# A change to a kernel

A Trainium2 kernel in raw Bass. Each change is traced through the code before it is run; then its result is given, and at the end why.

## The inputs

From the reference program:

~~~python
kernel_name = 'mk_audio_tower_d1_tok_audfeat768_r4_b19ad9'
~~~

The reference program's inputs, by name, type and shape:

~~~text
x: float32 [32, 125, 192]
L0_tok_w: float32 [192, 1]
L0_tok_b: float32 [1]
L0_attn_w_qkv: float32 [576, 192]
L0_attn_b_qkv: float32 [576]
L0_attn_w_proj: float32 [192, 192]
L0_attn_b_proj: float32 [192]
L0_attn_sw_qkv: float32 [576]
L0_attn_sw_proj: float32 [192]
L0_attn_s_a1: float32 [1]
L0_attn_s_attn: float32 [1]
L0_attn_s_a2: float32 [1]
L0_attn_s_a3: float32 [1]
L0_ffn_scale: float32 [192]
L0_ffn_gate_w: float32 [16, 192]
L0_ffn_gate_b: float32 [16]
L0_ffn_w1: float32 [16, 192, 384]
L0_ffn_b1: float32 [16, 384]
L0_ffn_w2: float32 [16, 192, 192]
L0_ffn_b2: float32 [16, 192]
~~~

## The kernel

This version passes the check below. Parts that the changes do not touch are left out, as marked.

~~~python
from contextlib import ExitStack
import numpy as np
import concourse.bass as bass
from concourse import mybir
ALU = mybir.AluOpType
ACT = mybir.ActivationFunctionType
AX = mybir.AxisListType.X
F32 = mybir.dt.float32
F16 = mybir.dt.float16
BF16 = mybir.dt.bfloat16
I8 = mybir.dt.int8
I16 = mybir.dt.int16
I32 = mybir.dt.int32
U16 = mybir.dt.uint16
B, N, C = 32, 125, 192
KEEP = 88
H, DH = 12, 16
E, FF = 16, 192
T = B * KEEP
TT = T // 128
NQ = B // 4
NT = 3 * NQ
MAIN = 96
# ... lines 24 to 33 stand in the diff
RATIO_M = float(np.float32((4.0 / 3.0) * (1.0 - 2.0 ** -9) * (1.0 + 2.0 ** -20))) * 2.0 ** 112
def audio_tower(nc, x, tok_w, tok_b, w_qkv, b_qkv, w_proj, b_proj, sw_qkv, sw_proj, s_a1, s_attn,
                s_a2, s_a3, ffn_scale, gate_w, gate_b, w1, b1, w2, b2, out):
    ctx = ExitStack()
    with ctx:
# ... lines 39 to 42 left out
        def sem(name):
            return ctx.enter_context(nc.semaphore(name))
        out_rows = out.rearrange("b n c -> (b n) c")
        base_dram = nc.dram_tensor("base_rows", (T, C), F32, kind="Internal").ap()
        arena = sb("arena", [128, B * C], F32)
        used = [0]
        def carve(shape, dt, size):
            count = int(np.prod(shape)) * size
            words = (count + 3) // 4
            view = arena[:, used[0]:used[0] + words].bitcast(dt) if dt != F32 else arena[:, used[0]:used[0] + words]
            used[0] += words
            if len(shape) == 2:
                return view.rearrange("p (a b) -> p a b", a=shape[0])
            if len(shape) == 3:
                return view.rearrange("p (a b c) -> p a b c", a=shape[0], b=shape[1])
            return view
# ... lines 59 to 70 left out
        w1s = sb("w1s", [128, 4, E, 2 * FF], F16)
        w2s = sb("w2s", [128, 4, E, C], F16)
        tT = sb("tT", [128, 3, T], F16)
        tE = sb("tE", [128, T], F16)
        fwT = sb("fwT", [MAIN, T], F16)
# ... lines 76 to 100 left out
        idh = sb("idh", [128, 128], F16)
# ... lines 102 to 127 left out
        b2s = sb("b2s", [MAIN, C], F16)
        stage_in = [stage, tT[:, :, :].rearrange("p a b -> p (a b)").bitcast(F32)[:, 0:3072].rearrange("p (e x) -> p e x", e=2)]
        w_nat = tE[0:MAIN, :].bitcast(F32)[:, 0:6 * C].rearrange("p (j c) -> p j c", j=6)
        wp_nat = fwT[:, :].bitcast(F32)[:, 0:2 * C].rearrange("p (j c) -> p j c", j=2)
        w_i8 = fwT[:, :].bitcast(I8)[:, 1536:1536 + 6 * C].rearrange("p (j c) -> p j c", j=6)
        wp_i8 = fwT[:, :].bitcast(I8)[:, 2688:2688 + 2 * C].rearrange("p (j c) -> p j c", j=2)
        w_wide = pTs[0:MAIN, :, :].rearrange("p a b -> p (a b)").bitcast(F16).rearrange("p (j c) -> p j c", j=6)
        wp_wide = S_w[0:MAIN, :, :].rearrange("p a b -> p (a b)").bitcast(BF16)[:, 0:768].rearrange("p (j h d) -> p j h d", j=2, h=H)
        junk = [buf[0:N, :, :].rearrange("p a b -> p (a b)")[:, C * i:C * i + C] for buf in (S_sq, S_e) for i in range(5)]
        diag = [buf[0:N, :, :].rearrange("p a b -> p (a b)").bitcast(F32)[:, 0:4 * N].rearrange("p (b n) -> p b n", b=4)
                for buf in (S_g, S_rho, S_rb, S_ratio)]
# ... lines 139 to 152 stand in the diff
        tw = pTs[:, :, :].rearrange("p a b -> p (a b)")[:, 0:3 * 2 * C].bitcast(F16).rearrange("p (i c) -> p i c", i=3)
        used[0] = 0
        based = [carve([3, C], F32, 4) for _ in range(2)]
        flat = stage[:, :, :].rearrange("p a b -> p (a b)")
        offs = [0]
        def cut(width):
            offs[0] += TT * width
            return flat[:, offs[0] - TT * width:offs[0]].rearrange("p (t w) -> p t w", t=TT)
        gates, marked = cut(E + 8), cut(E + 8)
        best, keep4 = cut(8), cut(8)
        fw, fw2, fwq = cut(E), cut(E), cut(E)
# ... lines 164 to 167 left out
        pS = pb("pS", [128, 4, 512], F32)
        pP = pb("pP", [128, 2, 1024], BF16)
        pO = pb("pO", [128, 512], F32)
        pX = pb("pX", [128, 512], F32)
# ... lines 172 to 174 left out
        xsel_ps = [pS[:, 2 * i:2 * i + 2, :].rearrange("p b (t c) -> p (b t) c", t=2)[:, 0:3, 0:C] for i in range(2)]
        bc_ps = [pO[:, 0:4 * N].rearrange("p (b n) -> p b n", b=4), pX[:, 0:4 * N].rearrange("p (b n) -> p b n", b=4)]
        wT_ps = [pP[:, i, :].bitcast(F16) for i in range(2)]
        wpT_ps = pS[:, 3, :].bitcast(BF16)[:, 0:HC * C].rearrange("p (c n) -> p c n", c=HC)
        xT_ps = pX[:, 0:C].bitcast(F16).rearrange("p (k n) -> p k n", k=3)
        v_ps = pX[0:MAIN, 0:2 * C].rearrange("p (b c) -> p b c", b=2)
        first_ps = [pX] + [pS[:, j, :] for j in range(4)] + [pO]
        v_first = [bank[0:MAIN, 0:2 * C].rearrange("p (b c) -> p b c", b=2) for bank in (pX, pS[:, 0, :])]
# ... lines 183 to 191 stand in the diff
            norm1 high1 low1 pool_steps xT_tail xr_filled xr_drained qk_cast v_8 v_cast
            scores_ready u_ready max_ready w_ready g_ready rho_ready pow_ready sq_ready e_ready
            sum_ready sum1_ready ln_ready y_ready ratio_ready rb_ready p_ready pT_ready pTs_ready o_ready
            o8_ready oq_ready proj_ready pr_a pr_b resid stats2
            dve_chain root2 var2 ssq2 base_ready base_saved norm2 scaled2 high2 low2 tT_filled tT_drained te_copied coeffs
# ... lines 197 to 209 stand in the diff
            return kf[:, col:col + 1]
        def low_halves(eng, pairs, full, done):
            eng.tensor_tensor(pairs[:, :, C:256], full[:, :, CA:C], pairs[:, :, CA:C], ALU.subtract).then_inc(done, 1)
            eng.tensor_tensor(pairs[:, :, 256:384], full[:, :, 0:CA], pairs[:, :, 0:CA], ALU.subtract).then_inc(done, 1)
        def tile_slots(eng, slot):
            for st in range(3):
                slot(st, st, st // 3)
            with eng.Fori(0, 2) as i:
                for st in range(3, 9):
# ... lines 219 to 232 stand in the diff
            def small(dst, src):
                sp.dma_start(dst, src, allow_slow_non_contiguous=True).then_inc(s["small_loaded"], 16)
            sp.dma_start(wtok[:, :], tok_w.rearrange("c o -> o c").partition_broadcast(N) if False else
                         tok_w.rearrange("c o -> (o c)").partition_broadcast(N)).then_inc(s["tok_loaded"], 16)
            for g in range(4):
                sp.dma_start(x_in[:, 8 * g:8 * g + 8, :],
# ... lines 239 to 241 left out
            sp.dma_start(w_nat, w_qkv.rearrange("(j p) c -> p j c", p=MAIN)).then_inc(s["nat_loaded"], 16)
            sp.dma_start(wp_nat, w_proj.rearrange("(j p) c -> p j c", p=MAIN)).then_inc(s["nat_loaded"], 16)
# ... lines 244 to 250 left out
            sp.wait_ge(s["pads_zeroed"], 2)
# ... lines 252 to 255 left out
            sp.wait_ge(s["extra_zero"], 1)
            gT = gate_w.rearrange("e c -> c e")
            for dst, src in ((extra[:, 0:E], gT[0:CA]), (extra[0:CB, E:2 * E], gT[CA:C]),
# ... lines 259 to 263 left out
                sp.dma_start(dst, src, allow_slow_non_contiguous=True).then_inc(s["extra_loaded"], 16)
            def load_pair(r, e):
                st, two = stage_in[r], bass.ds(e, 2)
                loads = [(st[:, :, 0:384], w1[two, 0:CA, :]), (st[:, :, 768:960], w2[two, 0:CA, :])]
                for p in (0, 64):
                    loads += [(st[p:p + CB, :, 384:768], w1[two, CA:C, :]), (st[p:p + CB, :, 960:1152], w2[two, CA:C, :])]
                for dst, src in loads:
                    sp.dma_start(dst, src.rearrange("e k f -> k e f")).then_inc(stage_loaded[r], 16)
                for p in (64, 96):
                    sp.dma_start(st[p:p + 1, :, 1152:1536], b1[two, :].unsqueeze(0)).then_inc(stage_loaded[r], 16)
            sp.wait_ge(s["zeroed"], 7)
            for r in range(2):
# ... lines 276 to 282 stand in the diff
                sp.wait_ge(s["base_ready"], 3 * (q + 1))
                row = 4 * KEEP * q
                sp.dma_start(base_dram[row:row + 3 * KEEP].rearrange("(i p) c -> p i c", p=KEEP),
                             based[r][0:KEEP, :, :]).then_inc(base_saved[r], 16)
                row += 3 * KEEP
                sp.dma_start(base_dram[row:row + 64].rearrange("(i p) c -> p i c", p=TAIL),
                             based[r][MAIN:128, 0:2, :]).then_inc(base_saved[r], 16)
                sp.dma_start(base_dram[row + 64:row + KEEP],
# ... lines 291 to 312 stand in the diff
            pool.memset(qkB[:, :], 0.0).then_inc(s["pads_zeroed"], 1)
            pool.memset(extra[:, :], 0.0).then_inc(s["extra_zero"], 1)
            for t in (idf, idh, idb):
# ... lines 316 to 326 left out
            for t in (WA, WD, stage[:, :, 1152:1536], stage_in[1][:, :, 1152:1536], vq[0], vq[1], wp_wide):
                pool.memset(t[tuple([slice(None)] * len(t.shape))], 0.0).then_inc(s["zeroed"], 1)
            def low_extra():
                pool.wait_ge(s["extra_high"], 4)
                for done, (dst, a, b) in enumerate(((gws[:, 1, :], extra[:, 0:E], gws[:, 0, :]),
                                                    (gws[0:CB, 3, :], extra[0:CB, E:2 * E], gws[0:CB, 2, :]),
                                                    (gws[96:128, 3, :], extra[96:128, 2 * E:3 * E], gws[96:128, 3, :]),
# ... lines 334 to 349 stand in the diff
                for j in range(4):
                    b = 4 * g + j
                    pool.wait_ge(s["ranked"], b + 1)
# ... lines 353 to 373 left out
            def settled():
                pool.sem_inc(s["pool_steps"], 1)
# ... lines 376 to 391 left out
            def slot(st, n, q):
                i, rn = st % 3, (st // 3 + 1) % 2
                if 2 <= st <= NT + 1:
                    pool.wait_ge(s["o8_ready"], n - 1)
                    if st >= 3:
                        pool.wait_ge(s["proj_ready"], n - 2)
                    settled()
                    pool.tensor_copy(oq[:, :], o8[:, :]).then_inc(s["oq_ready"], 1)
                if st == 22:
                    pool.wait_ge(s["nat8"], 8)
                    pool.wait_ge(s["oq_ready"], n - 1)
                    pool.memset(tE[64:128, :], 0.0).then_inc(s["te_ones"], 1)
                    for m, p in enumerate((64, 96)):
                        pool.wait_ge(s["te_ones"], m + 1)
# ... lines 406 to 413 stand in the diff
                    if i == 2:
                        cast_v(q + 1, rn, 0)
                        cast_v(q + 1, rn, 1)
                if i == 2 and st // 3 + 2 < NQ:
                    low_x(q + 2)
            tile_slots(pool, slot)
            for q in range(NQ):
                pool.wait_ge(s["scaled2"], q + 1)
                pool.wait_ge(s["high2"], q + 1)
                low_halves(pool, tw, ts_, s["low2"])
            pool.wait_ge(s["te_ones"], 3)
# ... lines 425 to 430 stand in the diff
            act.wait_ge(s["nat8"], 8)
            act.activation(w_wide[:, :, 0:C], w_i8, ACT.Copy).then_inc(s["nat_wide"], 1)
            act.activation(w_wide[:, :, C:256], w_i8[:, :, CA:C], ACT.Copy).then_inc(s["nat_wide"], 1)
            for j in range(2):
                act.activation(wp_wide[:, j, :, 0:DH], wp_i8[:, j, :].rearrange("p (h d) -> p h d", d=DH),
                               ACT.Copy).then_inc(s["nat_wide"], 1)
            act.wait_ge(s["wt_ps"], 3)
            for dst, src in ((WA, wT_ps[0]), (WD, wT_ps[1])):
                act.activation(dst[:, 0:768].rearrange("p (g d) -> p g d", d=32)[:, :, 0:DH],
                               src[:, 0:2 * C].rearrange("p (g d) -> p g d", d=DH), ACT.Copy).then_inc(s["wt_done"], 1)
                act.activation(dst[:, 768:768 + C], src[:, 2 * C:3 * C], ACT.Copy).then_inc(s["wt_done"], 1)
            act.activation(WpT[:, :, :], wpT_ps, ACT.Copy).then_inc(s["wt_done"], 1)
            def high_extra():
                act.wait_ge(s["extra_scaled"], 1)
                for dst, src in ((gws[:, 0, :], extra[:, 0:E]), (gws[:, 2, :], extra[:, E:2 * E]),
                                 (gws[64:128, 3, :], extra[64:128, 2 * E:3 * E]), (b2s[:, :], extra[0:MAIN, 3 * E:])):
# ... lines 447 to 462 stand in the diff
                if q == 0:
                    high_extra()
                if q == 1:
                    st = stage_in[0]
                    act.wait_ge(s["consts"], 1)
                    act.wait_ge(stage_loaded[0], 128)
                    act.activation(st[64:128, :, 1152:1344], st[64:128, :, 1152:1344], ACT.Copy, scale=WS)
                    act.activation(st[64:128, :, 1344:1536], st[64:128, :, 1344:1536], ACT.Identity, scale=WS,
                                   bias=one_ws[64:128, :]).then_inc(s["bias_scaled"], 1)
                    act.activation(st[:, :, 0:1152], st[:, :, 0:1152], ACT.Copy, scale=WS).then_inc(s["stage_scaled"], 1)
# ... lines 473 to 477 left out
            def high_x(q):
                act.wait_ge(s["norm1"], 3 * q + 3)
                act.activation(xw[:, :, 0:C], xn[:, :, :], ACT.Copy).then_inc(s["high1"], 1)
# ... lines 481 to 486 left out
            def quant_scores(n):
                act.wait_ge(s["scores_ready"], n + 1)
                act.activation(u_all, s_all, ACT.Identity, scale=k(K_UQ)).then_inc(s["u_ready"], 1)
# ... lines 490 to 495 left out
            def slot(st, n, q):
# ... lines 497 to 506 left out
                if 2 <= st <= NT + 1:
# ... lines 508 to 510 left out
                    act.activation(o8[:, :], pO[:, 0:384], ACT.Identity, scale=k(K_CO)).then_inc(s["o8_ready"], 1)
# ... lines 512 to 542 left out
                if st < NT:
                    act.wait_ge(s["ln_ready"], n + 1)
                    act.activation(S_sq[:, :, :], S_sq[:, :, :], ACT.Exp, scale=-1.0).then_inc(s["y_ready"], 1)
# ... lines 546 to 550 left out
            def base_rows(q):
                r = q % 2
                act.wait_ge(s["coeffs"], 1)
                if q >= 2:
                    act.wait_ge(base_saved[r], 48 * (q // 2))
# ... lines 556 to 559 left out
            def last_rows(q):
                act.wait_ge(s["tT_drained"], 6 * q + 6)
                act.activation(tE[0:CB, 4 * KEEP * q:4 * KEEP * (q + 1)], tT[0:CB, 2, 4 * KEEP * q:4 * KEEP * (q + 1)],
                               ACT.Copy).then_inc(s["te_copied"], 1)
            for q in range(NQ):
# ... lines 565 to 567 left out
                act.activation(tw[:, :, 0:C], ts_[:, :, :], ACT.Copy).then_inc(s["high2"], 1)
# ... lines 569 to 578 left out
            for col in (0, 64):
                act.activation(fwide[:, :, col:col + E], fw2[:, :, :], ACT.Copy).then_inc(s["fw_high"], 1)
            for g in range(3):
                act.wait_ge(s["fwT_filled"], g + 1)
# ... lines 583 to 606 stand in the diff
            def link(ins):
                chain[0] += 1
                ins.then_inc(s["dve_chain"], 1)
                dve.wait_ge(s["dve_chain"], chain[0])
# ... lines 611 to 620 left out
            dve.tensor_scalar(scoreb[:, :], score[:, :], sc[0:N, 0:1], None, ALU.add).then_inc(s["score_ready"], 1)
# ... lines 622 to 731 left out
            def slot(st, n, q):
# ... lines 733 to 780 left out
                if st < NT:
                    dve.wait_ge(s["g_ready"], n + 1)
                    dve.wait_ge(s["sq_ready"], n)
                    dve.scalar_tensor_tensor(S_rho[:, :, :], S_g[:, :, :], k(K_X), S_w[:, :, :], ALU.mult,
                                             ALU.subtract).then_inc(s["rho_ready"], 1)
                    dve.wait_ge(s["e_ready"], n)
                    dve.tensor_scalar(S_pow[:, :, :], S_g[:, :, :], 127.0, 128.0, ALU.add, ALU.mult).then_inc(s["pow_ready"], 1)
# ... lines 788 to 792 left out
                if st >= 3:
                    dve.wait_ge(s["pr_b"], n - 2)
                    dve.scalar_tensor_tensor(xsel[:, m, :], pr8[:, :], sc[:, 4:5], xsel[:, m, :], ALU.mult,
                                             ALU.add).then_inc(s["resid"], 1)
# ... lines 797 to 803 left out
                if st < NT:
# ... lines 805 to 812 left out
                    dve.tensor_reduce(esum[:, :], S_e[:, :, :], AX, ALU.add).then_inc(s["sum_ready"], 1)
# ... lines 814 to 818 left out
            for n in range(NT):
                ins = dve.bn_aggr(mv2[:, n, :], stb[:, n, :])
            link(ins)
            mean, var = mv2[:, :, 0], mv2[:, :, 1]
            dve.tensor_scalar(rs[:, 0, :], var, LN_EPS, None, ALU.add).then_inc(s["var2"], 1)
# ... lines 824 to 827 left out
            dve.tensor_scalar(rs[:, 3, :], rs[:, 3, :], LN_EPS, None, ALU.add).then_inc(s["ssq2"], 1)
            dve.wait_ge(s["root2"], 2)
            link(dve.reciprocal(rs[:, 5, :], rs[:, 4, :]))
# ... lines 831 to 837 stand in the diff
                    dve.wait_ge(s["tT_filled"], n + 1)
                    at = 4 * KEEP * q + KEEP * i
                    dve.tensor_copy(tT[:, :, at:at + KEEP], tT_ps[n % 2][:, :, 0:KEEP]).then_inc(s["tT_drained"], 1)
                    at = 4 * KEEP * q + 3 * KEEP + TAIL * i
                    m = min(TAIL, KEEP - TAIL * i)
                    dve.tensor_copy(tT[:, :, at:at + m], tT_ps[n % 2][:, :, MAIN:MAIN + m]).then_inc(s["tT_drained"], 1)
            for q in range(NQ):
# ... lines 845 to 855 left out
                                  ALU.mult).then_inc(s["scaled2"], 1)
                if q:
                    evac_tT(q - 1)
# ... lines 859 to 865 stand in the diff
            dve.tensor_scalar(gates[:, :, 0:E], gate_psum, 1.0 / (XS * WS), None, ALU.mult).then_inc(s["gates_ready"], 1)
            dve.wait_ge(s["gates_ready"], 1)
            for t in range(TT):
                ins = dve.max(best[:, t, :], gates[:, t, 0:E])
            ins.then_inc(s["best_ready"], 1)
# ... lines 871 to 874 left out
            for t in range(TT):
                ins = dve.match_replace(out=marked[:, t, :], in_to_replace=keep4[:, t, :], in_values=gates[:, t, :],
                                        imm_value=POS)
            ins.then_inc(s["marked_ready"], 1)
            dve.tensor_tensor(fw[:, :, :], gates[:, :, 0:E], best[:, :, 0:1].broadcast_to([128, TT, E]),
                              ALU.subtract).then_inc(s["gsub"], 1)
            dve.wait_ge(s["marked_ready"], 1)
            link(dve.tensor_scalar(fwq[:, :, :], marked[:, :, 0:E], POS, None, ALU.is_equal))
            dve.wait_ge(s["gexp"], 1)
            link(dve.tensor_tensor(fw[:, :, :], fw2[:, :, :], fwq[:, :, :], ALU.mult))
            link(dve.tensor_reduce(fsum[:, :], fw[:, :, :], AX, ALU.add))
# ... lines 886 to 935 stand in the diff
            def gather(g):
                pe.wait_ge(s["picked"], 4 * g + 4)
                if g >= 2:
                    pe.wait_ge(s["evac_x"], g - 1)
                for i in range(3):
                    pe.matmul(xsel_ps[g % 2][0:MAIN, i, :], pick[g % 2][:, i, :], x_in[:, 4 * g + i, :],
                              start=True, stop=True)
                    ins = pe.matmul(xsel_ps[g % 2][MAIN:128, i, :], pick[g % 2][:, 3, TAIL * i:TAIL * i + TAIL],
                                    x_in[:, 4 * g + 3, :], start=True, stop=True)
                ins.then_inc(s["gathered"], 1)
            for g in range(NQ):
# ... lines 947 to 952 left out
                if g == 1:
                    pe.wait_ge(s["nat_wide"], 4)
                    for kind in range(2):
                        for j in range(6):
                            ins = pe.transpose(wT_ps[kind][:, MAIN * j:MAIN * j + MAIN],
                                               w_wide[:, j, 128 * kind:128 * kind + 128], idh[0:MAIN, 0:MAIN])
                        ins.then_inc(s["wt_ps"], 1)
                    for c in range(HC):
                        for j in range(2):
                            ins = pe.transpose(wpT_ps[:, c, MAIN * j:MAIN * j + MAIN],
                                               wp_wide[:, j, 4 * c:4 * c + 4, :].rearrange("p h d -> p (h d)"), idb[0:MAIN, 0:MAIN])
                    ins.then_inc(s["wt_ps"], 1)
# ... lines 965 to 970 left out
            pe.wait_ge(s["evac_x"], NQ)
            pe.wait_ge(s["ranked"], B)
            def transpose_x(q, i):
                pe.wait_ge(s["xr_drained"], 11 * q + i)
                src = xw[:, i, :]
                pe.transpose(xT_ps[:, 0, :], src[:, 0:CA], idh[:, :])
                pe.transpose(xT_ps[:, 1, :], src[:, 256:384], idh[:, :])
                pe.transpose(xT_ps[:, 2, :], src[:, CA:CA + 128], idh[:, :]).then_inc(s["xr_filled"], 1)
            def project_qk(q, c, bank=pX):
                pe.wait_ge(s["xr_drained"], 11 * q + (3 + c) if bank is pX else 3)
                pe.wait_ge(s["xT_tail"], 3 * q + 3)
                for kind, W in enumerate((WA, WA, WD)):
                    ins = pe.matmul(bank[:, 0:384], W[:, 128 * c:128 * c + 128], xT[:, kind, :],
                                    start=kind == 0, stop=kind == 2)
                ins.then_inc(s["xr_filled"], 1)
            def project_v(q, h, bank=v_ps):
                pe.wait_ge(s["xr_drained"], 11 * q + (9 + h) if bank is v_ps else 9)
                for b in range(2):
                    i = 2 * h + b
                    for kind, W in enumerate((WA, WA, WD)):
                        ins = pe.matmul(bank[:, b, :], xT[:, kind, MAIN * i:MAIN * i + MAIN], W[:, 768:768 + C], start=kind == 0, stop=kind == 2)
                ins.then_inc(s["xr_filled"], 1)
            def scores(n, Q, i, r):
                pe.wait_ge(s["qk_cast"], 6 * Q + 6)
                pe.wait_ge(s["u_ready"], n)
                for c in range(HC):
                    for rows, at, m, b in ((slice(0, MAIN), MAIN * i, MAIN, i),
                                           (slice(MAIN, 128), 3 * MAIN + TAIL * i, TAIL, 3)):
                        for j in range(4):
                            blk = slice(32 * j, 32 * j + 32)
                            ins = pe.matmul(pS[rows, j, KEEP * c:KEEP * c + KEEP], qT[r][blk, c, at:at + m],
# ... lines 1002 to 1013 left out
            def slot(st, n, q):
# ... lines 1015 to 1029 left out
                if 1 <= st <= NT:
# ... lines 1031 to 1033 left out
                    for h in range(8):
                        ins = pe.transpose(pP[0:KEEP, 0, 128 * h:128 * h + 128], S_p[:, h, :].bitcast(BF16), idb[:, :])
# ... lines 1036 to 1038 left out
                    for h in range(8, 12):
                        ins = pe.transpose(pP[0:KEEP, 1, 128 * (h - 8):128 * (h - 8) + 128], S_p[:, h, :].bitcast(BF16),
# ... lines 1041 to 1048 left out
                if 2 <= st <= NT + 1:
# ... lines 1050 to 1053 left out
                    for c in range(HC):
                        ins = pe.matmul(proj_ps, oq[:, 128 * c:128 * c + 128], WpT[:, c, :],
                                        start=c == 0, stop=c == HC - 1)
                    ins.then_inc(s["proj_ready"], 1)
                if 1 <= st <= NT:
# ... lines 1059 to 1064 left out
                    for c in range(HC):
                        for j in range(4):
                            for b, lo, hi in ((ip, 0, MAIN), (3, MAIN, 128)):
                                ins = pe.matmul(pO[32 * j:32 * j + 32, 128 * c + lo:128 * c + hi],
                                                vq[rp][0:KEEP, b, 4 * c + j, :], pTs[0:KEEP, 3 * j + c, lo:hi],
                                                start=True, stop=True)
                    ins.then_inc(s["o_ready"], 1)
# ... lines 1072 to 1075 left out
            pe.wait_ge(s["xr_drained"], 11 * NQ)
            for q in range(NQ):
                pe.wait_ge(s["low2"], 2 * q + 2)
                for i in range(3):
# ... lines 1080 to 1082 left out
                    src, dst = tw[:, i, :], tT_ps[n % 2]
                    pe.transpose(dst[:, 0, :], src[:, 0:CA], idh[:, :])
                    pe.transpose(dst[:, 1, :], src[:, 256:384], idh[:, :])
                    pe.transpose(dst[:, 2, :], src[:, CA:CA + 128], idh[:, :]).then_inc(s["tT_filled"], 1)
            pe.wait_ge(s["te_copied"], NQ)
# ... lines 1088 to 1090 left out
            for t in range(TT):
                cols = slice(128 * t, 128 * t + 128)
                for n, (lhs, kind) in enumerate(((tT[:, 0, cols], 0), (tT[:, 0, cols], 1), (tT[:, 1, cols], 0),
                                                 (tT[:, 2, cols], 2), (tE[:, cols], 3))):
                    ins = pe.matmul(gate_psum[:, t, :], lhs, gws[:, kind, :], start=n == 0, stop=n == 4)
            ins.then_inc(s["gate_filled"], 1)
            def transpose_weights():
                pe.wait_ge(s["fw_low"], 1)
                for t in range(TT):
                    if t == 16:
                        pe.wait_ge(s["fwT_ready"], 1)
                    ins = pe.transpose(fwT_psum[t // 8][:, 128 * (t % 8):128 * (t % 8) + 128], fwide[:, t, :], idh[:, :])
# ... lines 1103 to 1155 stand in the diff
_OUTS = [((B, KEEP, C), 'float32')]
def kernel(**inputs):
    import numpy as _np
# ... lines 1159 to 1174 left out
~~~

## The check

Each version is built for the chip and then run in the instruction-level simulator with its race detector on. The run must end, and the outputs must be finite and agree with the reference within bounds. A version can fail by a data race, a semaphore race, a deadlock, NaN or inf, wrong values, a read of memory that it has not written, or a refusal by the build. The simulator fills memory that was never written with NaN and refuses most reads of bytes that still belong to an earlier tile.

## Change 1, to the kernel above

~~~diff
--- before.py
+++ after.py
@@ -24,10 +24,13 @@
 TAIL = 32
 HC = 3
 CA, CB = 128, C - 128
+BLOCK = 256
+NB = T // BLOCK
 XS = 16.0
 WS = 64.0
 LN_EPS = 1e-5
 C0 = 0.35815147
+G7 = 7.0 / (1.0 + float(np.exp(-1.702 * 7.0)))
 TINY = 2.0 ** -60
 NEG = -3.0e38
 POS = 3.0e38
@@ -139,14 +142,15 @@
         pick = [buf[0:N, :, :].rearrange("p a b -> p (a b)").bitcast(F32)[:, 0:4 * MAIN].rearrange("p (b n) -> p b n", b=4)
                 for buf in (S_pow, S_p)]
         used[0] = 0
-        glu = carve([2, FF], F32, 4)
-        lin = [carve([2, FF], F32, 4) for _ in range(2)]
-        gsig = [carve([2, FF], F32, 4) for _ in range(2)]
-        act_f = carve([2, FF], F32, 4)
-        aw = [carve([2, 2 * FF], F16, 2) for _ in range(2)]
-        aT = [carve([2, 384], F16, 2) for _ in range(2)]
-        base_in = [carve([C], F32, 4) for _ in range(2)]
-        res = [carve([C], F32, 4) for _ in range(2)]
+        lin = [carve([2, BLOCK], F32, 4) for _ in range(2)]
+        gsig = [carve([2, BLOCK], F32, 4) for _ in range(2)]
+        act_f = [carve([2, BLOCK], F32, 4) for _ in range(2)]
+        av = [carve([3, BLOCK], F16, 2) for _ in range(2)]
+        high_b = [carve([BLOCK], F16, 2) for _ in range(2)]
+        base_in = carve([2, C], F32, 4)
+        base2 = carve([2, C], F32, 4)
+        acc = carve([2, C], F32, 4)
+        res = carve([2, C], F32, 4)
         assert used[0] <= B * C
         tn = S_sq[:, :, :].rearrange("p a b -> p (a b)")[:, 0:3 * C].rearrange("p (i c) -> p i c", i=3)
         ts_ = S_e[:, :, :].rearrange("p a b -> p (a b)")[:, 0:3 * C].rearrange("p (i c) -> p i c", i=3)
@@ -183,9 +187,11 @@
         tT_ps = [b[:, 0:C].bitcast(F16).rearrange("p (k n) -> p k n", k=3) for b in (pX, pO)]
         gate_psum = pP[:, 0, :].bitcast(F32)[:, 0:TT * E].rearrange("p (t e) -> p t e", t=TT)
         fwT_psum = [b[0:MAIN, :].bitcast(F16) for b in (pX, pO, pX)]
-        hid_ps = [pS[:, 0:2, 0:2 * FF], pS[:, 2:4, 0:2 * FF]]
-        aT_ps = [b[:, 0:384].bitcast(F16).rearrange("p (e n) -> p e n", e=2) for b in (pX, pO)]
-        sum_ps = [pP[:, i, :].bitcast(F32)[:, 0:C] for i in range(2)]
+        hidG = [pS[:, i, 0:BLOCK] for i in range(2)]
+        hidL = [pS[:, 2 + i, 0:BLOCK] for i in range(2)]
+        hidC = [pP[:, i, :].bitcast(F32)[:, 0:BLOCK] for i in range(2)]
+        bias_ps = [pP[:, i, :].bitcast(F32)[:, BLOCK:BLOCK + C] for i in range(2)]
+        y_ps = [bank[:, 0:2 * C].rearrange("p (j c) -> p j c", j=2) for bank in (pX, pO)]
         names = """tok_loaded small_loaded pads_zeroed nat_loaded nat8 nat_wide zeroed wt_ps wt_done consts
             iota_ready masks_ready
             scored score_ready diag_ready bcast tied ranked picked gathered evac_x stat_a stat_b var1 root1 rstd1
@@ -197,13 +203,11 @@
             te_ones stage_scaled bias_scaled stage_high stage_low extra_loaded extra_scaled extra_high extra_low extra_zero
             gate_filled gates_ready best_ready keep_ready marked_ready gsub gexp fw_ready fw_zero fw_high fw_low
             fwT_filled fwT_ready
-            h_ready g_done l_done gs_ready a_ready hi_ready lo_ready aT_filled aTs_ready mm2_done
-            res_ready""".split()
+            h_ready l_done gs_ready a_ready hi_ready lo_ready mm2_done bias_used y_used base_loaded
+            out_stored""".split()
         s = {n: sem(n) for n in names}
         x_loaded = [sem(f"x_loaded{i}") for i in range(4)]
         stage_loaded = [sem(f"stage_loaded{i}") for i in range(2)]
-        base_loaded = [sem(f"base_loaded{i}") for i in range(2)]
-        out_stored = [sem(f"out_stored{i}") for i in range(2)]
         base_saved = [sem(f"base_saved{i}") for i in range(2)]
         K_UQ, K_X, K_IX, K_GB, K_C, K_NB2, K_KK, K_CO, K_TINY, K_LNE = range(10)
         def k(col):
@@ -219,14 +223,15 @@
                     slot(st, i * 6 + st, i * 2 + st // 3)
             for st in range(15, NT + 3):
                 slot(st, st, st // 3)
-        def pair_slots(eng, slot):
-            for st in range(16):
+        COLUMNS = ((0, FF, 0), (FF + CA, 2 * FF, FF), (FF, FF + CA, 2 * CA))
+        def block_slots(eng, slot):
+            for st in range(E):
                 slot(st, st, 0)
-            with eng.Fori(1, TT // 2) as i:
-                for st in range(16):
-                    slot(st + 16, i * 16 + st, i)
-            for st in range(16, 19):
-                slot(st + 16 * (TT // 2 - 1), 8 * TT + st - 16, TT // 2)
+            with eng.Fori(1, NB) as i:
+                for st in range(E):
+                    slot(st + E, i * E + st, i)
+            for st in range(E, E + 3):
+                slot(st + E * (NB - 1), E * NB + st - E, NB)
         block = ctx.enter_context(nc.Block())
         @block.sync
         def _(sp):
@@ -276,7 +281,7 @@
                 load_pair(r, 2 * r)
             with sp.Fori(1, E // 4) as i:
                 for r in range(2):
-                    sp.wait_ge(s["stage_low"], i * 20 + 10 * (r - 1))
+                    sp.wait_ge(s["stage_low"], i * 22 + 11 * (r - 1))
                     load_pair(r, i * 4 + 2 * r)
             for q in range(NQ):
                 r = q % 2
@@ -291,22 +296,20 @@
                              based[r][MAIN:MAIN + KEEP - 64, 2, :]).then_inc(base_saved[r], 16)
             for r in range(2):
                 sp.wait_ge(base_saved[r], 48 * NQ // 2)
-            def load_base(r, t):
-                sp.dma_start(base_in[r], base_dram[bass.ts(t, 128), :]).then_inc(base_loaded[r], 16)
-            def store(r, t, count):
-                sp.wait_ge(s["res_ready"], count)
-                sp.dma_start(out_rows[bass.ts(t, 128), :], res[r]).then_inc(out_stored[r], 16)
-            for r in range(2):
-                sp.sem_inc(out_stored[r], 16)
-                load_base(r, r)
-            with sp.Fori(0, TT // 2 - 1) as i:
-                for r in range(2):
-                    store(r, i * 2 + r, i * 2 + (r + 1))
-                    load_base(r, i * 2 + (r + 2))
-            for r in range(2):
-                store(r, TT - 2 + r, TT - 1 + r)
-            for r in range(2):
-                sp.wait_ge(out_stored[r], 16 * TT // 2 + 16)
+            def load_base(b):
+                sp.dma_start(base_in, base_dram[bass.ts(b, BLOCK), :].rearrange("(j p) c -> p j c", p=128)).then_inc(s["base_loaded"], 16)
+            def store(b):
+                sp.dma_start(out_rows[bass.ts(b, BLOCK), :].rearrange("(j p) c -> p j c", p=128), res).then_inc(s["out_stored"], 16)
+            sp.sem_inc(s["out_stored"], 16)
+            load_base(0)
+            with sp.Fori(1, NB) as i:
+                sp.wait_ge(s["bias_used"], i * 2)
+                load_base(i)
+                sp.wait_ge(s["y_used"], i * 2 * E)
+                store(i - 1)
+            sp.wait_ge(s["y_used"], 2 * E * NB)
+            store(NB - 1)
+            sp.wait_ge(s["out_stored"], 16 * NB + 16)
         @block.gpsimd
         def _(pool):
             pool.memset(qkA[:, :], 0.0).then_inc(s["pads_zeroed"], 1)
@@ -334,16 +337,18 @@
                                                     (b2s[64:MAIN, :], extra[64:MAIN, 3 * E:], b2s[64:MAIN, :]))):
                     pool.wait_ge(s["extra_low"], done)
                     pool.tensor_tensor(dst, a, b, ALU.subtract).then_inc(s["extra_low"], 1)
-            def low_expert(m, e, r, half):
-                st, done = stage_in[r][:, half, :], m * 10 + 5 * half
-                pool.wait_ge(s["stage_high"], m * 3 + 3)
-                for k_, (rows, kind, ws, at, width) in enumerate(((slice(0, 128), 0, w1s, 0, 384), (slice(0, CB), 2, w1s, 384, 384),
-                                                                  (slice(96, 128), 3, w1s, 1152, 384), (slice(0, 128), 0, w2s, 768, C),
-                                                                  (slice(0, CB), 2, w2s, 960, C))):
-                    if k_ or half or not isinstance(m, int) or m:
-                        pool.wait_ge(s["stage_low"], done + k_)
-                    pool.tensor_tensor(ws[rows, min(kind + 1, 3), e, :], st[rows, at:at + width],
-                                       ws[rows, kind, e, :], ALU.subtract).then_inc(s["stage_low"], 1)
+            def low_pair(m, e, r, first):
+                st, two = stage_in[r], bass.ds(e, 2)
+                pool.wait_ge(s["stage_high"], m * 7 + 7)
+                parts = [(slice(0, 128), 0, w1s, a, b - a, to) for a, b, to in COLUMNS]
+                parts += [(slice(0, CB), 2, w1s, 384 + a, b - a, to) for a, b, to in COLUMNS]
+                parts += [(slice(96, 128), 3, w1s, 1152 + a, b - a, to) for a, b, to in COLUMNS]
+                parts += [(slice(0, 128), 0, w2s, 768, C, 0), (slice(0, CB), 2, w2s, 960, C, 0)]
+                for done, (rows, kind, ws, at, width, to) in enumerate(parts):
+                    if done or not first:
+                        pool.wait_ge(s["stage_low"], m * 11 + done)
+                    pool.tensor_tensor(ws[rows, min(kind + 1, 3), two, to:to + width], st[rows, :, at:at + width],
+                                       ws[rows, kind, two, to:to + width], ALU.subtract).then_inc(s["stage_low"], 1)
             def pick_tokens(g):
                 if g >= 2:
                     pool.wait_ge(s["gathered"], g - 1)
@@ -406,8 +411,7 @@
                         pool.memset(tE[p:p + 1, :], XS).then_inc(s["te_ones"], 1)
                     pool.wait_ge(s["te_ones"], 3)
                 if i == 0 and st < NT:
-                    for half in range(2):
-                        low_expert(q, q * 2 + half, st // 3 % 2, half)
+                    low_pair(q, q * 2, st // 3 % 2, st == 0)
                 if st // 3 + 1 < NQ:
                     if i == 1:
                         cast_qk(q + 1, rn)
@@ -425,6 +429,18 @@
             pool.wait_ge(s["fw_high"], 2)
             pool.tensor_tensor(fwide[:, :, 32:32 + E], fw2[:, :, :], fwide[:, :, 0:E],
                                ALU.subtract).then_inc(s["fw_low"], 1)
+            def low_values(st, p, it):
+                r = st % 2
+                if st < E * NB:
+                    pool.wait_ge(s["hi_ready"], p * 3 + 1)
+                    if st >= 1:
+                        pool.wait_ge(s["lo_ready"], p * 2)
+                    pool.tensor_tensor(av[r][:, 1, :], act_f[r][:, 0, :], av[r][:, 0, :], ALU.subtract).then_inc(s["lo_ready"], 1)
+                    pool.wait_ge(s["hi_ready"], p * 3 + 3)
+                    pool.wait_ge(s["lo_ready"], p * 2 + 1)
+                    pool.tensor_tensor(av[r][64:128, 2, :], act_f[r][64:128, 1, :], high_b[r][64:128, :],
+                                       ALU.subtract).then_inc(s["lo_ready"], 1)
+            block_slots(pool, low_values)
         @block.scalar
         def _(act):
             act.wait_ge(s["zeroed"], 7)
@@ -447,16 +463,18 @@
                     act.activation(dst, src, ACT.Copy).then_inc(s["extra_high"], 1)
             def high_bias(m, e, r):
                 act.wait_ge(s["bias_scaled"], m + 1)
-                act.activation(w1s[64:128, 3, bass.ds(e, 2), :], stage_in[r][64:128, :, 1152:1536],
-                               ACT.Copy).then_inc(s["stage_high"], 1)
+                for a, b, to in COLUMNS:
+                    act.activation(w1s[64:128, 3, bass.ds(e, 2), to:to + b - a], stage_in[r][64:128, :, 1152 + a:1152 + b],
+                                   ACT.Copy).then_inc(s["stage_high"], 1)
                 act.wait_ge(s["stage_scaled"], m + 1)
                 act.activation(w2s[:, 0:4:2, bass.ds(e, 2), :].rearrange("p k e f -> p e k f"),
                                stage_in[r][:, :, 768:1152].rearrange("p e (k f) -> p e k f", k=2),
                                ACT.Copy).then_inc(s["stage_high"], 1)
             def high_w1(e, r):
-                act.activation(w1s[:, 0:4:2, bass.ds(e, 2), :].rearrange("p k e f -> p e k f"),
-                               stage_in[r][:, :, 0:768].rearrange("p e (k f) -> p e k f", k=2),
-                               ACT.Copy).then_inc(s["stage_high"], 1)
+                for a, b, to in COLUMNS:
+                    act.activation(w1s[:, 0:4:2, bass.ds(e, 2), to:to + b - a].rearrange("p k e f -> p e k f"),
+                                   stage_in[r][:, :, 0:768].rearrange("p e (k f) -> p e k f", k=2)[:, :, :, a:b],
+                                   ACT.Copy).then_inc(s["stage_high"], 1)
             for q in range(NQ):
                 act.wait_ge(s["gathered"], q + 1)
                 act.activation(xsel[:, 3 * q:3 * q + 3, :], xsel_ps[q % 2], ACT.Copy).then_inc(s["evac_x"], 1)
@@ -583,24 +601,25 @@
                 m = min(8, TT - 8 * g)
                 act.activation(fwT[:, 1024 * g:1024 * g + 128 * m], fwT_psum[g][:, 0:128 * m],
                                ACT.Copy).then_inc(s["fwT_ready"], 1)
-            def pair(st, p, it):
+            def gate_values(st, p, it):
                 r = st % 2
-                if 1 <= st <= 8 * TT:
-                    act.wait_ge(s["a_ready"], 2 * p)
-                    if st >= 3:
-                        act.wait_ge(s["aT_filled"], p - 2)
-                    act.activation(aw[1 - r][:, :, 0:FF], act_f, ACT.Copy).then_inc(s["hi_ready"], 1)
-                if st < 8 * TT:
-                    act.wait_ge(s["g_done"], p + 1)
+                if st < E * NB:
+                    act.wait_ge(s["h_ready"], p + 1)
                     if st >= 2:
-                        act.wait_ge(s["a_ready"], 2 * p - 2)
-                    act.activation(gsig[r], glu, ACT.Gelu_apprx_sigmoid).then_inc(s["gs_ready"], 1)
-                if 2 <= st <= 8 * TT + 1:
-                    act.wait_ge(s["aT_filled"], p - 1)
-                    if st >= 4:
-                        act.wait_ge(s["mm2_done"], p - 3)
-                    act.activation(aT[r], aT_ps[r], ACT.Copy).then_inc(s["aTs_ready"], 1)
-            pair_slots(act, pair)
+                        act.wait_ge(s["a_ready"], p * 2 - 2)
+                    act.activation(gsig[r][:, 0, :], hidG[r], ACT.Gelu_apprx_sigmoid,
+                                   scale=1.0 / (XS * WS)).then_inc(s["gs_ready"], 1)
+                    act.activation(gsig[r][64:128, 1, :], hidC[r][0:64, :], ACT.Gelu_apprx_sigmoid,
+                                   scale=1.0 / (XS * WS)).then_inc(s["gs_ready"], 1)
+                    if st >= 2:
+                        act.wait_ge(s["mm2_done"], p - 1)
+                        act.wait_ge(s["lo_ready"], p * 2 - 2)
+                    act.wait_ge(s["a_ready"], p * 2 + 1)
+                    act.activation(av[r][:, 0, :], act_f[r][:, 0, :], ACT.Copy).then_inc(s["hi_ready"], 1)
+                    act.wait_ge(s["a_ready"], p * 2 + 2)
+                    act.activation(high_b[r][64:128, :], act_f[r][64:128, 1, :], ACT.Copy).then_inc(s["hi_ready"], 1)
+                    act.activation(av[r][0:64, 2, :], act_f[r][64:128, 1, :], ACT.Copy).then_inc(s["hi_ready"], 1)
+            block_slots(act, gate_values)
         @block.vector
         def _(dve):
             chain = [0]
@@ -831,7 +850,7 @@
             link(dve.scalar_tensor_tensor(rs[:, 5, :], rs[:, 5, :], XS, rs[:, 2, :], ALU.mult, ALU.mult))
             link(dve.scalar_tensor_tensor(rs[:, 0, :], mean, -1.0, rs[:, 2, :], ALU.mult, ALU.mult))
             dve.tensor_scalar(rs[:, 1, :], rs[:, 2, :], 1.0, None, ALU.add).then_inc(s["coeffs"], 1)
-            dve.wait_ge(s["stage_low"], 5 * E)
+            dve.wait_ge(s["stage_low"], 11 * E // 2)
             def evac_tT(q):
                 for i in range(3):
                     n = 3 * q + i
@@ -859,7 +878,7 @@
             evac_tT(NQ - 1)
             dve.wait_ge(s["scaled2"], NQ)
             dve.wait_ge(s["norm2"], NT)
-            dve.wait_ge(s["stage_low"], 5 * E)
+            dve.wait_ge(s["stage_low"], 11 * E // 2)
             dve.memset(fwide[:, :, :], 0.0).then_inc(s["fw_zero"], 1)
             link(dve.memset(gates[:, :, E:], NEG))
             dve.wait_ge(s["gate_filled"], 1)
@@ -886,50 +905,45 @@
             link(dve.reciprocal(frec[:, :], fsum[:, :]))
             link(dve.tensor_tensor(fwq[:, :, :], fw[:, :, :], frec[:, :].unsqueeze(2).broadcast_to([128, TT, E]), ALU.mult))
             dve.tensor_scalar(fw2[:, :, :], fwq[:, :, :], 256.0, None, ALU.mult).then_inc(s["fw_ready"], 1)
-            link(dve.tensor_scalar(fwq[:, :, :], fwq[:, :, :], 0.25, None, ALU.mult))
-            def finish_tile(tpar, t, iters):
-                dve.wait_ge(s["mm2_done"], t * 8 + 8)
-                dve.wait_ge(base_loaded[tpar], iters * 16 + 16)
-                dve.wait_ge(out_stored[tpar], iters * 16 + 16)
-                dve.scalar_tensor_tensor(res[tpar], sum_ps[tpar], 2.0 ** -14, base_in[tpar], ALU.mult,
-                                         ALU.add).then_inc(s["res_ready"], 1)
-            def pair(st, p, it):
-                r = st % 2
-                if 1 <= st <= 8 * TT:
-                    t = it * 2 + (st % 16) // 8 - (st % 8 == 0)
-                    dve.wait_ge(s["gs_ready"], p)
-                    dve.wait_ge(s["l_done"], p)
+            link(dve.tensor_scalar(fwq[:, :, :], fwq[:, :, :], 1.0 / (XS * WS * WS), None, ALU.mult))
+            def expert_values(st, p, it):
+                r, k_ = st % 2, st % E
+                if st >= 3:
+                    e, b = (st - 3) % E, it if k_ >= 3 else it - 1
+                    dve.wait_ge(s["mm2_done"], p - 2)
+                    if e == 0:
+                        dve.wait_ge(s["bias_used"], b * 2 + 2)
+                    if e == E - 1:
+                        dve.wait_ge(s["out_stored"], b * 16 + 16)
+                    if st >= 4:
+                        dve.wait_ge(s["y_used"], p * 2 - 6)
+                    for j in range(2):
+                        dve.scalar_tensor_tensor((res if e == E - 1 else acc)[:, j, :], y_ps[1 - r][:, j, :],
+                                                 fwq[:, b * 2 + j, e:e + 1], (base2 if e == 0 else acc)[:, j, :],
+                                                 ALU.mult, ALU.add).then_inc(s["y_used"], 1)
+                if st < E * NB:
+                    dve.wait_ge(s["h_ready"], p + 1)
                     if st >= 2:
-                        dve.wait_ge(s["hi_ready"], p - 1)
-                        dve.wait_ge(s["lo_ready"], 2 * p - 2)
-                    for e in range(2):
-                        ee = 2 * ((st - 1) % 8) + e
-                        dve.scalar_tensor_tensor(act_f[:, e, :], gsig[1 - r][:, e, :], fwq[:, t, ee:ee + 1],
-                                                 lin[1 - r][:, e, :], ALU.mult, ALU.mult).then_inc(s["a_ready"], 1)
-                if st < 8 * TT:
-                    dve.wait_ge(s["h_ready"], p + 1)
-                    dve.wait_ge(s["gs_ready"], p)
-                    dve.tensor_scalar(glu, hid_ps[r][:, :, 0:FF], 1.0 / (XS * WS), 7.0, ALU.mult,
-                                      ALU.min).then_inc(s["g_done"], 1)
-                if 1 <= st <= 8 * TT:
-                    dve.wait_ge(s["a_ready"], 2 * p)
-                    dve.wait_ge(s["hi_ready"], p)
-                    low_halves(dve, aw[1 - r], act_f, s["lo_ready"])
-                if st < 8 * TT:
+                        dve.wait_ge(s["a_ready"], p * 2 - 2)
+                    dve.tensor_scalar(lin[r][:, 0, :], hidL[r], -6.0 * XS * WS, 8.0 * XS * WS, ALU.max,
+                                      ALU.min).then_inc(s["l_done"], 1)
+                    dve.tensor_scalar(lin[r][64:128, 1, :], hidC[r][64:128, :], -6.0 * XS * WS, 8.0 * XS * WS, ALU.max,
+                                      ALU.min).then_inc(s["l_done"], 1)
                     if st >= 2:
-                        dve.wait_ge(s["a_ready"], 2 * p - 2)
-                    dve.tensor_scalar(lin[r], hid_ps[r][:, :, FF:2 * FF], -6.0 * XS * WS, 8.0 * XS * WS, ALU.max,
-                                      ALU.min).then_inc(s["l_done"], 1)
-                if st == 12:
-                    finish_tile(0, 0, 0)
-                elif st % 16 == 4 and 16 < st < 8 * TT:
-                    finish_tile(1, it * 2 - 1, it - 1)
-                elif st % 16 == 12 and st < 8 * TT:
-                    finish_tile(0, it * 2, it)
+                        dve.wait_ge(s["hi_ready"], p * 3 - 3)
+                        dve.wait_ge(s["lo_ready"], p * 2 - 2)
+                    for m, rows in enumerate((slice(0, 128), slice(64, 128))):
+                        dve.wait_ge(s["gs_ready"], p * 2 + (m + 1))
+                        dve.wait_ge(s["l_done"], p * 2 + (m + 1))
+                        dve.scalar_tensor_tensor(act_f[r][rows, m, :], gsig[r][rows, m, :], G7, lin[r][rows, m, :], ALU.min,
+                                                 ALU.mult).then_inc(s["a_ready"], 1)
+                    if k_ in (1, 2):
+                        dve.wait_ge(s["base_loaded"], it * 16 + 16)
+                        dve.scalar_tensor_tensor(base2[:, k_ - 1, :], bias_ps[r], 1.0 / (256.0 * WS), base_in[:, k_ - 1, :],
+                                                 ALU.mult, ALU.add).then_inc(s["bias_used"], 1)
             for r in range(2):
                 dve.wait_ge(base_saved[r], 48 * NQ // 2)
-            pair_slots(dve, pair)
-            finish_tile(1, TT - 1, TT // 2 - 1)
+            block_slots(dve, expert_values)
         @block.tensor
         def _(pe):
             pe.wait_ge(s["masks_ready"], 5)
@@ -1103,53 +1117,41 @@
                     if t % 8 == 7 or t == TT - 1:
                         ins.then_inc(s["fwT_filled"], 1)
                 pe.wait_ge(s["fwT_ready"], 3)
-            pe.wait_ge(s["stage_low"], 5 * E)
-            def pair(st, p, it):
-                r = st % 2
-                if st < 8 * TT:
-                    t = it * 2 + (st % 16) // 8
+            pe.wait_ge(s["stage_low"], 11 * E // 2)
+            def products(st, p, it):
+                r, k_ = st % 2, st % E
+                if st == 1:
+                    transpose_weights()
+                if st < E * NB:
                     if st >= 2:
-                        pe.wait_ge(s["l_done"], p - 1)
-                        pe.wait_ge(s["g_done"], p - 1)
-                    for e in range(2):
-                        ee = 2 * (st % 8) + e
-                        for n, (lhs, kind) in enumerate(((tT[:, 0, bass.ts(t, 128)], 0), (tT[:, 0, bass.ts(t, 128)], 1),
-                                                         (tT[:, 1, bass.ts(t, 128)], 0), (tT[:, 2, bass.ts(t, 128)], 2),
-                                                         (tE[:, bass.ts(t, 128)], 3))):
-                            ins = pe.matmul(hid_ps[r][:, e, :], lhs, w1s[:, kind, ee, :], start=n == 0, stop=n == 4)
+                        pe.wait_ge(s["l_done"], p * 2 - 2)
+                        pe.wait_ge(s["gs_ready"], p * 2 - 2)
+                    if k_ in (3, 4):
+                        pe.wait_ge(s["bias_used"], it * 2 + (k_ - 2))
+                    if k_ in (1, 2):
+                        pe.matmul(bias_ps[r], fwT[:, bass.ts(it * 2 + (k_ - 1), 128)], b2s[:, :], start=True, stop=True)
+                    cols = bass.ts(it, BLOCK)
+                    for window, dst in enumerate((hidG[r], hidC[r], hidL[r])):
+                        for n, (kind, rhs) in enumerate(((0, tT[:, 0, cols]), (0, tT[:, 1, cols]), (1, tT[:, 0, cols]),
+                                                         (2, tT[:, 2, cols]), (3, tE[:, cols]))):
+                            ins = pe.matmul(dst, w1s[:, kind, k_, 128 * window:128 * window + 128], rhs, start=n == 0,
+                                            stop=n == 4)
                     ins.then_inc(s["h_ready"], 1)
-                if st == 2:
-                    transpose_weights()
-                if 2 <= st <= 8 * TT + 1:
-                    pe.wait_ge(s["hi_ready"], p - 1)
-                    pe.wait_ge(s["lo_ready"], 2 * p - 2)
+                if 2 <= st <= E * NB + 1:
+                    e = (st - 2) % E
+                    pe.wait_ge(s["hi_ready"], p * 3 - 3)
+                    pe.wait_ge(s["lo_ready"], p * 2 - 2)
                     if st >= 4:
-                        pe.wait_ge(s["aTs_ready"], p - 3)
-                    for e in range(2):
-                        src = aw[r][:, e, :]
-                        dst = aT_ps[r][:, e, :].rearrange("p (k n) -> p k n", k=3)
-                        pe.transpose(dst[:, 0, :], src[:, 0:CA], idh[:, :])
-                        pe.transpose(dst[:, 1, :], src[:, 256:384], idh[:, :])
-                        ins = pe.transpose(dst[:, 2, :], src[:, CA:CA + 128], idh[:, :])
-                    ins.then_inc(s["aT_filled"], 1)
-                if st >= 3:
-                    pst = st - 3
-                    tpar = (pst // 8) % 2
-                    if pst % 8 == 0:
-                        if pst >= 16:
-                            pe.wait_ge(s["res_ready"], it * 2 + (tpar - 1))
-                        pe.matmul(sum_ps[tpar], fwT[:, bass.ts(it * 2 + tpar, 128)], b2s[:, :], start=True, stop=False)
-                    pe.wait_ge(s["aTs_ready"], p - 2)
-                    for e in range(2):
-                        ee = 2 * (pst % 8) + e
-                        src = aT[1 - r][:, e, :].rearrange("p (k n) -> p k n", k=3)
-                        last = pst % 8 == 7 and e == 1
+                        pe.wait_ge(s["y_used"], p * 2 - 6)
+                    for j in range(2):
+                        tok = slice(128 * j, 128 * j + 128)
                         for n, (lhs, kind, rows) in enumerate(((0, 0, 128), (0, 1, 128), (1, 0, 128), (2, 2, 128),
                                                                (2, 3, CB))):
-                            ins = pe.matmul(sum_ps[tpar], src[0:rows, lhs, :], w2s[0:rows, kind, ee, :], start=False,
-                                            stop=last and n == 4)
+                            ins = pe.matmul(y_ps[r][:, j, :], av[r][0:rows, lhs, tok], w2s[0:rows, kind, e, :],
+                                            start=n == 0, stop=n == 4)
                     ins.then_inc(s["mm2_done"], 1)
-            pair_slots(pe, pair)
+            pe.wait_ge(s["gates_ready"], 1)
+            block_slots(pe, products)
 _INS = ['x', 'L0_tok_w', 'L0_tok_b', 'L0_attn_w_qkv', 'L0_attn_b_qkv', 'L0_attn_w_proj', 'L0_attn_b_proj',
         'L0_attn_sw_qkv', 'L0_attn_sw_proj', 'L0_attn_s_a1', 'L0_attn_s_attn', 'L0_attn_s_a2', 'L0_attn_s_a3',
         'L0_ffn_scale', 'L0_ffn_gate_w', 'L0_ffn_gate_b', 'L0_ffn_w1', 'L0_ffn_b1', 'L0_ffn_w2', 'L0_ffn_b2']
~~~

### Trace

1. Hunks in order.
- Constants: BLOCK=256, NB=T//256=2816/256=11, G7.
- Carve in arena: lin, gsig, act_f, av, high_b, base_in, base2, acc, res.
- PSUM views: hidG pS[0..1], hidL pS[2..3], hidC and bias_ps in the two pP banks, y_ps in pX and pO.
- Semaphores: base_loaded and out_stored become single; bias_used and y_used are new.
- block_slots: st 0..15, Fori(1,11), three tail slots.
- Sync: stage_low threshold 22/11, load_base, store.
- Pool: low_pair (11 increments per pair), low_values.
- Act: high_bias (3+1), high_w1 (3), gate_values.
- Vector: 11*E//2=88 waits, fwq scale, expert_values.
- PE: products, transposed hidden products.

2. Space. lin 2·512, gsig 1024, act_f 1024, av 2·384=768, high_b 2·128=256, base_in, base2, acc, res 4·384=1536. The sum is 5632 words; the arena has 32·192=6144. The assertion holds. `based` is carved from 0 to 1152 and overlaps lin and gsig[0]; DVE waits `base_saved` before block_slots. ACT writes gsig only after h_ready from PE. Is that ordered after base_saved? ACT's first gsig[0] write covers words 1024–1535, overlapping based[1] (576–1151). PE starts after gates_ready, which DVE issues before its base_saved wait. A possible race: the DMA reading based[1] against the ACT write of gsig[0]. In the old layout glu 0–767, lin 768–2303, gsig 2304 on; ACT wrote nothing in 0–1152 there.

3. Testing that question. base_saved[1]'s last DMA is q=7, NQ=8; it starts after base_ready 24. Who orders ACT against it? ACT's base_rows writes based itself; its waits are `base_saved[r], 48*(q//2)` with q up to 7, thus at most 144, never 192. ACT lines 569–578 are left out, and might include a wait. Printed lines on the route: ACT gate_values waits `h_ready`≥1 from PE, PE waited `stage_low` 88 and `gates_ready`; none descends visibly from base_saved full. carve detail: [2,256] F32 gives 512 words each: lin[0] 0–511, lin[1] 512–1023, gsig[0] 1024–1535. based[1] is 576–1151. So gsig[0][:, 0, 0:128] overlaps the source of the q=7 stores. Then a_ready comes later, but the first gsig write at st=0 is before any DVE a_ready. However, ACT st=0 waits only h_ready≥1.

4. Does anything else tie it? SP issues the base stores, then waits base_saved 192 on both, then `sp.sem_inc(s["out_stored"], 16)` and load_base(0). ACT does not wait on out_stored. PE st=0: waits st≥2 lines are skipped; k_=0 has no bias wait. PE h_ready 1 therefore depends on tT, tE, w1s and gates_ready. DVE's gates_ready follows gate_filled, in turn after te_copied, low2 and so on. stage_low≥88 is unrelated to base_saved. So base_saved is not an ancestor unless lines 569–578 or 871–874 hold it. Those lie mainly around gexp and fw_high waits for the gate path; they belong to the passing code, which did not need such a wait on ACT.

5. Does the vector clock catch it through DVE? st=0 ACT needs h_ready 1 only. transpose_weights runs in PE st=1, after h_ready 1, so even fw_ready is not an ancestor by PE. But ACT's own program order has the fwT copies before block_slots, which wait `fwT_filled`, which PE issues at st=1 after fw_low, which pool issues after fw_high. So ACT's st=0 is after fw_ready, on DVE before `dve.wait_ge(base_saved...)`. Still no base_saved ancestor. In time the DMA would long be finished, but a detector of orderings would see two accesses with no chain.

6. Alternative: base_rows order against base_saved in DVE earlier? evac_tT uses tT_filled and tT_ps, scaled2 for q uses norm2 and tn, neither uses based. The printed DVE wait is only at the end. The question remains open with the DMA read against ACT write: SP waits `base_ready` 24 and issues; nothing returns to ACT.

7. stage_low counts. low_pair has 3+3+3+2=11 parts; eight pairs give 88. SP waits i·22+11(r−1): for i=1, r=0 gives 11, r=1 gives 22. stage_high: 3+1+3=7 per pair; pool waits 7m+7. In parts, kind 3 uses min(4,3)=3, in place, as before. These close.

COLUMNS: (0,192)→0, (320,384)→192, (192,320)→256. Widths sum to 384. Window 0: gate 0–127; window 1: gate 128–191 on partitions 0–63, linear 128–191 on 64–127; window 2: linear 0–127. hidG, hidC, hidL agree.

8. Values. gsig = gelu of unclamped gate, `ALU.min` G7 against the gelu at 7, the same by monotonicity above 7. The lower side is identical. lin is XS·WS scaled; fwq now 1/(XS·WS·WS), product y carries WS from w2. fwq of 256·w lives in fwT, b2s carries WS, so bias scale 1/(256·WS) fits. The lin bounds clamp (-6,8) include b1's +1. av fp16 of act up to 7·8·1024=57344, below 65504: finite.

9. Partition moves. ACT reads hidC[0:64] and writes gsig[64:128]; av[0:64] from act_f[64:128]; pool av[64:128] reads 64:128. Starts 0 and 64 are quadrant starts. PE uses av[0:128, 2] with w2s kind 2 and [0:CB] with kind 3: kind 2 rows 64–127 duplicate the high weights (loaded at p 64), low part times high; fits.

10. PSUM sharing. hidC and bias_ps share a pP bank; bias start=True clears bits, then hidC groups open afterwards; the bias is complete. At st=3 PE waits bias_used 1 before rewriting bank 1. DVE bias read at st=1 vs ACT hidC read in the same bank: ACT reads hidC at gs_ready p·2+2, for which DVE waits in the a_ready loop before the bias read. DVE's l_done hidC read against ACT's hidC read at st has no order: DVE reads `hidC[r][64:128]` in quadrants 2–3, ACT quadrants 0–1. The Trainium skill says different quadrants do not collide. PE writing waits both l_done and gs_ready 2p−2: closed. gate_psum sits in pP[0]; gates_ready guards it. y_ps on pX/pO against fwT_psum: PE waits fwT_ready 3. y at st≥4 waits y_used 2p−6 = 2(p−3); closed.

11. Other counts. base_loaded: load i after bias_used 2i. Store i−1 after y_used 32i. DVE overwrites res after out_stored b·16+16: seed 16 plus b stores. One store in flight. For load 0 base_loaded 16. DVE waits of base2 rewriting at k_=1 of the next block: previous reads at e=0 carry y_used increments, which DVE has waited for by then. acc same-engine waits y_used 2p−6 equal both prior increments. These close.

lo_ready at pool st≥1 waits 2p; hi_ready at ACT 3p+1 follows mm2_done p−1 for av reuse. Deadlock check: ACT st=2 waits mm2_done 1, PE does mm2 for st 0 in slot 2 after h_ready 3. PE's slot-2 hidden needs gs_ready 2: available. No cycle.

12. Weighing. Counts, scales, banks and deadlock close. What stays open is the ACT write to gsig[0] over words 1024–1151 while SP's last read of based[1] is ordered only with SP and DVE. If a left-out ACT line waits for the full base_saved it vanishes, but the printed lines show none. The forecast is a data race at the first gate activation.

Verdict before the run: it fails with a data race (chance of passing: 36 in 100).

### Result

The version failed with a data race.

~~~text
RaceCondition: Single-core race (core 0)
WRITE(arena) without proper synchronization with prior op READ(arena) that updates base_saved1 to 160, but this WRITE only waited on base_saved1 >= 144. The prior op is SDMA packets on HWDGE queue of SP (qSPDynamicHW) engines 0,1,2,3,4,5,6,7,8,9,10 (#120 on engine 0).
Prior Instruction I-208 :  SP DMACopy wait:S[base_ready]>=24 out=[dt.float32@base_rows_set+473088:[[192, 88], [16896, 3], [1, 192]]] in=[dt.float32@arena_set+576:[[6144, 88], [192, 3], [1, 192]]] queue=qSPDynamicHW mode=Copy oob_is_err=True cce_op=AluOpType.bypass single_packet=False ant_dge_precooked=True  update:S[base_saved1]+=16
Current Instruction I-2380 : ACT Activation wait:S[h_ready]>=1 out=[dt.float32@arena_set+1024:[[6144, 128], [1, 256]]] in=[dt.float32@pS_set:[[2048, 128], [1, 256]], 0, 0.0009765625, 0] func=ActivationFunctionType.Gelu_apprx_sigmoid  update:S[gs_ready]++1
~~~

## Trying a fix

Steps 2, 3 and 6 name this fault. ACT's first write of `gsig[0]`, arena words 1024 to 1279, meets SP's read of `based[1]`, words 576 to 1151. That last store group runs `base_saved1` from 144 to 192; ACT has waited only for 144. ACT needs the full count, as DVE has.

~~~diff
--- before.py
+++ after.py
@@ -620,4 +620,5 @@
                     act.activation(high_b[r][64:128, :], act_f[r][64:128, 1, :], ACT.Copy).then_inc(s["hi_ready"], 1)
                     act.activation(av[r][0:64, 2, :], act_f[r][64:128, 1, :], ACT.Copy).then_inc(s["hi_ready"], 1)
+            act.wait_ge(base_saved[1], 48 * NQ // 2)
             block_slots(act, gate_values)
         @block.vector
~~~

Four groups of three stores give 192 on `base_saved[1]`, so ACT writes `gsig[0]` only after every read of `based[1]`. `based[0]` ends at word 576, clear of `gsig`, and DVE already waits before writing `lin`. The stores depend on `base_ready`, issued before the expert blocks, so no cycle arises. The remaining risk is a later fault that this race hid, in a left-out arena user or the values; the printed counts close. Chance of passing: 82 in 100.

The patched version passed the check.

The run confirms that one wait on `base_saved[1]` for 192 cures the fault by a real ordering; the patched version was not run on a chip. `based[0]` needs no wait by ACT. What is given up is the overlap of ACT's first gate activations with the last stores. That `base_ready` is "issued before the expert blocks" rests on left-out lines; the passing run shows no deadlock. The carve order is another place to mend: with `act_f`, which only DVE writes and only after its wait, carved before `gsig`, ACT would write nothing over `based`; that was not run.

## Why change 1 failed

Unsynchronised access to the same memory is a hazard, as the Trainium skill's overview states. An engine's compute write into words that another engine's DMA still reads needs that DMA's completion on the writer's own wait chain, here through the full count of `base_saved[1]`. In the earlier kernel `gsig` began at word 1152, the first word past `based`, and `glu` and `lin` over `based` were written by DVE, after its wait. The gate work makes it likely that the DMA ends first on a chip, but nothing guarantees it.

The trace in hindsight. Steps 2 and 3 decided it. Steps 4 and 5 rightly closed the other routes through `out_stored`, `gates_ready` and the `fwT` copies. Step 2 misstates the old layout: with FF = 192 each [2, FF] buffer takes 384 words, so `glu` was 0–383, `lin` 384–1151 and `gsig` began at 1152; its conclusion that ACT wrote nothing over `based` there still holds. Step 2 also gives ACT's first write as words 1024–1535, the whole of `gsig[0]`; the message shows 256 words, 1024–1279. Steps 3, 4 and 12 left open whether a left-out ACT line, such as one of 569–578, waits for the full count, and step 4 guessed what 871–874 hold; the message settles this, since ACT had only waited for 144. The patched version passed, so none of the counts, scales and banks closed in steps 7 to 11 fails the check.

To carry over. When a change moves buffers carved from a shared arena, lay the new word ranges over the old ones and check, for each engine that first writes an overlapping buffer, that its own wait chain reaches the final completion count of the DMAs still reading there.
